# A change to a kernel

A Trainium2 kernel in Tile for eight cores. Each change is traced through the code before it is run; then its result is given, and at the end why.

## The inputs

From the reference program:

~~~python
kernel_name = 'mk_conv_seq_d1_conv_nhwc256_79adce'
def setup_float32(seed: int = 0):
    np.random.seed(seed)
    _w = jnp.asarray
    def _rec_inputs():
        import jax
        import jax.numpy as jnp
        _gk = jax.random.key(0)
        x = -0.0002928 + 1 * jax.random.normal(jax.random.fold_in(_gk, 1), (4, 64, 64, 256), jnp.float32)
        return x
    x = _rec_inputs()
    def _L0_conv_setup():
        import jax, jax.numpy as jnp
        import numpy as np
        key = jax.random.key(0)
        ks = jax.random.split(key, 8)
        B, W, H, C = (4, 64, 64, 256)
        C2 = C // 2
        s = 0.05
        x = jax.random.normal(ks[0], (B, W, H, C), dtype=jnp.float32)
        Wq = jax.random.normal(ks[1], (C, C2), dtype=jnp.float32) * s
        bq = jax.random.normal(ks[2], (C2,), dtype=jnp.float32) * s
        Wk = jax.random.normal(ks[3], (C, C2), dtype=jnp.float32) * s
        bk = jax.random.normal(ks[4], (C2,), dtype=jnp.float32) * s
        Wv = jax.random.normal(ks[5], (C, C), dtype=jnp.float32) * s
        bv = jax.random.normal(ks[6], (C,), dtype=jnp.float32) * s
        gamma = jnp.array([0.5], dtype=jnp.float32)
        return {'x': x, 'Wq': Wq, 'bq': bq, 'Wk': Wk, 'bk': bk, 'Wv': Wv, 'bv': bv, 'gamma': gamma}
    _L0_conv_all = _L0_conv_setup()
    _L0_conv_in = {k: v for k, v in _L0_conv_all.items() if k in ('Wq', 'bq', 'Wk', 'bk', 'Wv', 'bv', 'gamma', )}
    del _L0_conv_all
    return {
        "x": x,
        "L0_conv_Wq": _L0_conv_in["Wq"],
        "L0_conv_bq": _L0_conv_in["bq"],
        "L0_conv_Wk": _L0_conv_in["Wk"],
        "L0_conv_bk": _L0_conv_in["bk"],
        "L0_conv_Wv": _L0_conv_in["Wv"],
        "L0_conv_bv": _L0_conv_in["bv"],
        "L0_conv_gamma": _L0_conv_in["gamma"],
    }
def setup_inputs():
    return {k: jnp.asarray(v).astype(jnp.bfloat16) for k, v in setup_float32(0).items()}
~~~

## The kernel

This version passes the check below.

~~~python
from contextlib import ExitStack
from concourse import bass, masks, mybir
from concourse import replica_groups as RG
from concourse.libnrt import PhysicalAddress
F32 = mybir.dt.float32
I32 = mybir.dt.int32
BF16 = mybir.dt.bfloat16
ACTF = mybir.ActivationFunctionType
ALU = mybir.AluOpType
AX = mybir.AxisListType
ET = mybir.EngineType
CHUNKS = [(0, 512), (512, 512), (1024, 512), (1536, 256), (1792, 256)]
NP = 19
SUMLAG = 3
SPREAD = 3
S_MIN = 2.0**-80
S_MAX = 2.0**100
def input_shard_spec():
    return {"x": (("core_a", "core_b"), None, None, None)}
def _peer(arm, r):
    base = arm.logical - arm.logical % 8
    me = RG.logical_to_physical_core_id(arm.logical, arm.node_id_4)
    to = RG.logical_to_physical_core_id(base + r, arm.node_id_4)
    pa = PhysicalAddress.from_phys(to)
    mask = RG.get_dma_mask_from_physical(me, to)
    return dict(pid=pa.pnc, routing_id=arm.pa.rid, dma_engine_mask=mask)
def _n_engines(arm, src, dst):
    base = arm.logical - arm.logical % 8
    a = RG.logical_to_physical_core_id(base + src, arm.node_id_4)
    b = RG.logical_to_physical_core_id(base + dst, arm.node_id_4)
    return bin(RG.get_dma_mask_from_physical(a, b)).count("1")
def kernel(tc, ins, outs):
    nc = tc.nc
    x, out = ins["x"], outs[0]
    xf = x[:, :, :, :].flatten()
    nch = len(CHUNKS)
    h_v = nc.vector.partition_id() % 2
    slot_v = [h_v, 1 - h_v]
    h_a = nc.scalar.partition_id() % 2
    slot_a = [h_a, 1 - h_a]
    with (
        tc.sbuf_pool(name="const", bufs=1) as cp,
        tc.sbuf_pool(name="work", bufs=1) as wp,
        ExitStack() as main,
    ):
        ones = cp.tile([128, 512], BF16, name="ones")
        nc.vector.memset(ones[:], 1.0)
        one1 = cp.tile([1, 1], F32, name="one1")
        nc.vector.memset(one1[:], 1.0)
        ident = cp.tile([128, 128], BF16, name="ident")
        masks.make_identity(nc, ident[:])
        so = cp.tile([128, 2, 16, 128], BF16, name="so")
        xT = cp.tile([128, 2, 8, 2, 128], BF16, name="xT")
        xsrc = xf.rearrange("(c g k j e) -> c g k j e", c=128, g=2, k=2, j=8)
        xr = cp.tile([128, 2, 2, 1024], BF16, name="xr")
        xrsrc = xf.rearrange("(c g a k e) -> c g a k e", c=128, g=2, a=2, k=2)
        wqk = cp.tile([128, 2, 256], BF16, name="wqk")
        wv = cp.tile([128, 2, 256], BF16, name="wv")
        bqk = cp.tile([128, 256], BF16, name="bqk")
        bvt = cp.tile([128, 2], BF16, name="bvt")
        gam = cp.tile([128, 1], BF16, name="gam")
        bvf = cp.tile([128, 2], F32, name="bvf")
        gamf = cp.tile([128, 1], F32, name="gamf")
        tiny = cp.tile([128, 1], F32, name="tiny")
        nc.gpsimd.memset(tiny[:], 1e-35)
        sh = cp.tile([128, 1], F32, name="sh")
        tl = cp.tile([1, 1], F32, name="tl")
        for arm in tc.SwitchCoreId([ET.SP], n=128):
            k = arm.logical % 2
            for g in range(2):
                for j0 in range(0, 8, 4):
                    nc.sync.dma_start_transpose(
                        out=xT[:, g, j0 : j0 + 4].rearrange("p j k c -> p (j k) c"),
                        in_=xsrc[:, g, k, j0 : j0 + 4, :].rearrange("c j e -> c (j e)"),
                    )
        def load_w(dst, name):
            nc.scalar.dma_start(out=dst, in_=ins[name][:, :].rearrange("(k p) d -> p k d", p=128))
        load_w(wqk[:, :, 128:256], "L0_conv_Wk")
        nc.scalar.dma_start(out=bqk[:, 128:256], in_=ins["L0_conv_bk"][:].partition_broadcast(128))
        load_w(wqk[:, :, 0:128], "L0_conv_Wq")
        nc.scalar.dma_start(out=bqk[:, 0:128], in_=ins["L0_conv_bq"][:].partition_broadcast(128))
        load_w(wv[:], "L0_conv_Wv")
        nc.gpsimd.dma_start(
            out=bvt[:], in_=ins["L0_conv_bv"][:].rearrange("(k p) -> p k", p=128), allow_slow_non_contiguous=True
        )
        nc.gpsimd.dma_start(out=gam[:], in_=ins["L0_conv_gamma"][:].partition_broadcast(128))
        nc.scalar.activation(out=tl[:], in_=one1[:], func=ACTF.Exp)
        Q = cp.tile([128, 16, 128], BF16, name="Q")
        Ks = cp.tile([128, 128], BF16, name="Ks")
        Ko, Kr = [cp.tile([128, 2, 8, 128], BF16, name=f"K{o}") for o in "or"]
        Vo, Vr = [cp.tile([128, 2, 4, 2, 256], BF16, name=f"V{o}") for o in "or"]
        wl = CHUNKS[-1][1]
        units = [(ci, 0, 2, 0, CHUNKS[ci][1]) for ci in range(nch - 2)]
        units += [(nch - 2, g, 1, 0, CHUNKS[-2][1]) for g in range(2)]
        units += [(nch - 1, 0, 1, 0, wl), (nch - 1, 1, 1, 0, 128), (nch - 1, 1, 1, 128, 64), (nch - 1, 1, 1, 192, 64)]
        recv = [cp.tile([128, 8, gn, cw], BF16, name=f"recv{i}") for i, (_, _, gn, _, cw) in enumerate(units)]
        lim = cp.tile([128, 16], F32, name="lim")
        flag = cp.tile([128, 16], BF16, name="flag")
        fall = cp.tile([128, 8, 16], BF16, name="fall")
        fint = cp.tile([128, 1], I32, name="fint")
        def kt(rho):
            return (Kr if rho // 8 % 2 else Ko)[:, rho // 16, rho % 8, :]
        def vt(rho):
            return (Vr if rho // 16 else Vo)[:, rho // 8 % 2, rho % 8 // 2, rho % 2, :]
        Qf = Q[:].rearrange("c j d -> c (j d)")
        ov = ovs = out[:, :, :, :].rearrange("b w h c -> b (w h c)").rearrange(
            "b (c g a k n) -> c b k g a n", c=128, g=2, a=2, k=2
        )
        with tc.collective(
            replica_groups=[list(range(8))],
            shared_outs=[Kr[:], Vr[:], fall[:]] + [t[:] for t in recv],
            sems=3 + len(units),
        ) as cc, tc.manual_schedule(engines={ET.PE, ET.DVE, ET.Activation}):
            early_t, early_p = ExitStack(), ExitStack()
            tp = early_t.enter_context(tc.psum_pool(name="early_t", bufs=4))
            qp = early_p.enter_context(tc.psum_pool(name="early_p", bufs=4, side="right"))
            def ps_t(shape, dt=F32):
                return tp.tile(shape, dt, name="t", tag="t", bufs=4)
            def ps_p(shape, dt=F32):
                return qp.tile(shape, dt, name="q", tag="q", bufs=4)
            def ps_e(shape, dt=F32):
                return pe.tile(shape, dt, name="e", tag="e", bufs=2)
            def ps_a(shape, dt=F32):
                return pa.tile(shape, dt, name="a", tag="a", bufs=2)
            warm = ps_t([128, 512])
            for i in range(6):
                nc.tensor.matmul(warm[:], lhsT=ones[:, 0:128], rhs=ones[:], start=True, stop=True)
            bb = bqk[:].rearrange("c (a d) -> c a d", a=2)
            def proj(ps, g, js, c0, c1):
                for i, j in enumerate(js):
                    for k in range(2):
                        nc.tensor.matmul(
                            ps[:, i, :],
                            lhsT=xT[:, g, j, k, :],
                            rhs=wqk[:, k, c0:c1],
                            start=k == 0,
                            stop=k == 1,
                        )
            def kput(ps, g, j0, nj):
                nc.vector.tensor_tensor(
                    out=Ko[:, bass.ds(slot_v[g], 1), j0 : j0 + nj, :].rearrange("c o j d -> c (o j) d"),
                    in0=ps,
                    in1=bb[:, 1:2, :].to_broadcast([128, nj, 128]),
                    op=ALU.add,
                )
            def qput(ps, g, q):
                i0 = g * 8 + 4 * q
                nc.vector.tensor_tensor(
                    out=Q[:, i0 : i0 + 4, :], in0=ps, in1=bb[:, 0:1, :].to_broadcast([128, 4, 128]), op=ALU.add
                )
            def qproj(g, q):
                ps = ps_a([128, 4, 128])
                proj(ps, g, range(4 * q, 4 * q + 4), 0, 128)
                qput(ps[:], g, q)
            def vproj(jp, e, dve=False, alloc=ps_a):
                ps = alloc([128, 2, 256])
                for jj in range(2):
                    for k in range(2):
                        nc.tensor.matmul(
                            ps[:, jj, :],
                            lhsT=wv[:, k, e * 128 : (e + 1) * 128],
                            rhs=xT[:, :, 2 * jp + jj, k, :],
                            start=k == 0,
                            stop=k == 1,
                        )
                jl = 2 * jp % 4
                dst = Vo[:, bass.ds((slot_v if dve else slot_a)[jp // 2], 1), jl : jl + 2, e, :].rearrange(
                    "p o j c -> p (o j) c"
                )
                if dve:
                    nc.vector.tensor_scalar(
                        out=dst, in0=ps[:], scalar1=bvf[:, e : e + 1], scalar2=None, op0=ALU.add
                    )
                else:
                    nc.scalar.activation(out=dst, in_=ps[:], func=ACTF.Identity, bias=bvt[:, e : e + 1])
            def send_k():
                for arm in tc.SwitchCoreId([ET.Pool], n=128):
                    r = arm.logical % 8
                    for i in range(2):
                        cc.remote_dma(Kr[:, i], Ko[:, 1 - i], remote_sem=cc.sems[0], **_peer(arm, r ^ 1))
                    cc.wait_inc(cc.sems[0], 2 * _n_engines(arm, r ^ 1, r), acquire=[Kr[:]])
            def send_v():
                for arm in tc.SwitchCoreId([ET.Pool], n=128):
                    r = arm.logical % 8
                    for i in range(2):
                        cc.remote_dma(Vr[:, i], Vo[:, 1 - i], remote_sem=cc.sems[1], **_peer(arm, r ^ 1))
                    for a in range(2):
                        nc.gpsimd.dma_start(out=xr[:, :, a, :], in_=xrsrc[:, :, a, r % 2, :])
                    cc.wait_inc(cc.sems[1], 2 * _n_engines(arm, r ^ 1, r), acquire=[Vr[:]])
            mx = wp.tile([128, 1], BF16, name="mx")
            m1 = wp.tile([1, 1], BF16, name="m1")
            nshift = cp.tile([128, 1], F32, name="nshift")
            def kproj(g, q):
                ps = ps_p([128, 4, 128])
                proj(ps, g, range(4 * q, 4 * q + 4), 128, 256)
                kput(ps[:], g, 4 * q, 4)
                return ps
            psk = kproj(0, 0)
            psq = ps_p([128, 4, 128])
            proj(psq, 0, range(4), 0, 128)
            nc.vector.tensor_tensor(out=Ks[:], in0=psk[:, 0, :], in1=bb[:, 1, :], op=ALU.add)
            qput(psq[:], 0, 0)
            kproj(0, 1)
            psq = ps_p([128, 4, 128])
            proj(psq, 0, range(4, 8), 0, 128)
            pse = ps_t([128, 512])
            nc.tensor.matmul(pse[:], lhsT=Ks[:], rhs=Qf[:, 0:512], start=True, stop=True)
            nc.vector.reduce_max(out=mx[:], in_=pse[:], axis=AX.X)
            nc.vector.tensor_copy(out=bvf[:], in_=bvt[:])
            qput(psq[:], 0, 1)
            v00 = ps_p([128, 2, 256])
            psk = ps_p([128, 4, 128])
            proj(psk, 1, range(4), 128, 256)
            kput(psk[:], 1, 0, 4)
            vproj(0, 0, alloc=lambda shape: v00)
            vproj(0, 1, alloc=ps_t)
            psm = ps_t([1, 128], BF16)
            nc.tensor.transpose(out=psm[:], in_=mx[:], identity=ident[:])
            nc.vector.reduce_max(out=m1[:], in_=psm[:], axis=AX.X)
            psk = ps_p([128, 4, 128])
            proj(psk, 1, range(4, 8), 128, 256)
            kput(psk[:], 1, 4, 4)
            send_k()
            psb = ps_p([128, 1])
            vproj(1, 0, alloc=ps_p)
            nc.tensor.matmul(psb[:], lhsT=ones[0:1, 0:128], rhs=m1[:], start=True, stop=True)
            nc.vector.tensor_scalar(out=sh[:], in0=psb[:], scalar1=-2.0, scalar2=80.0, op0=ALU.mult, op1=ALU.add)
            nc.vector.tensor_scalar(out=nshift[:], in0=psb[:], scalar1=-1.0, scalar2=16.0, op0=ALU.mult, op1=ALU.add)
            nc.vector.tensor_tensor(out=nshift[:], in0=nshift[:], in1=sh[:], op=ALU.min)
            vproj(1, 1, True, alloc=ps_p)
            early_t.close()
            pe = main.enter_context(tc.psum_pool(name="pe", bufs=2))
            fill = [
                lambda: None,
                lambda: (vproj(2, 0, True), qproj(1, 0)),
                lambda: vproj(2, 1, True),
                lambda: vproj(3, 0, True),
                lambda: (vproj(3, 1, True), send_v()),
                lambda: qproj(1, 1),
                lambda: nc.vector.tensor_copy(out=gamf[:], in_=gam[:]),
            ]
            steps = []
            for ci, (n0, w) in enumerate(CHUNKS):
                T = 1024 // w
                for t in range(0, 32, T):
                    steps.append((ci, n0, w, T, t))
            P, acc, acs, pair, rinv = {}, {}, {}, {}, {}
            sfin = {}
            todo = []
            def emit_e(i):
                ci, n0, w, T, t = steps[i]
                ps = ps_e([128, T, w])
                for u in range(T):
                    nc.tensor.matmul(ps[:, u, :], lhsT=kt(t + u), rhs=Qf[:, n0 : n0 + w], start=True, stop=True)
                p = wp.tile([128, T, w], BF16, name="p", tag="p", bufs=NP)
                nc.scalar.activation(out=p[:], in_=ps[:], func=ACTF.Exp, bias=nshift[:, 0:1], scale=1.0)
                P[i] = p
                if t // T % 2:
                    todo.append((i + (4 if i < 12 else 0), i))
            def fold(cur, m, w, dt):
                while m > 1:
                    m //= 2
                    nxt = wp.tile([128, m, w], dt, name="part", tag=f"part{m}{dt}", bufs=1)
                    nc.vector.tensor_tensor(out=nxt[:], in0=cur[:, 0:m, :], in1=cur[:, m : 2 * m, :], op=ALU.add)
                    cur = nxt
                return cur
            def emit_adds(i):
                ci, n0, w, T, t = steps[i]
                j = t // T
                p = P[i]
                pr = wp.tile([128, T, w], BF16, name="pr", tag="pr", bufs=2)
                nc.vector.tensor_tensor(out=pr[:], in0=P[i - 1][:], in1=p[:], op=ALU.add)
                if j == 1:
                    pair[ci] = pr
                    return
                if j == 3:
                    acs[ci] = wp.tile([128, T, w], F32, name="acs", tag="acs", bufs=2)
                src = pair[ci] if j == 3 else acs[ci]
                if ci == nch - 1 and t + T >= 32 - 2 * T:
                    if t + T < 32:
                        nc.vector.tensor_tensor(out=acs[ci][:], in0=src[:], in1=pr[:], op=ALU.add)
                        early = fold(acs[ci], T, w, F32)
                        acs[ci] = early
                    else:
                        late = fold(pr, T, w, BF16)
                        sb = wp.tile([128, 1, w], BF16, name="fold", tag="fold1", bufs=2)
                        nc.vector.tensor_tensor(out=sb[:], in0=src[:], in1=late[:], op=ALU.add)
                        sfin[i + 4] = (ci, sb, w)
                    return
                nc.vector.tensor_tensor(out=acs[ci][:], in0=src[:], in1=pr[:], op=ALU.add)
                if t + T == 32:
                    cur, m = acs[ci], T
                    while m > 1:
                        m //= 2
                        nxt = wp.tile([128, m, w], BF16 if m == 1 else F32, name="fold", tag=f"fold{m}", bufs=2)
                        nc.vector.tensor_tensor(out=nxt[:], in0=cur[:, 0:m, :], in1=cur[:, m : 2 * m, :], op=ALU.add)
                        cur = nxt
                    sfin[i + (4 if ci < SPREAD else 3)] = (ci, cur, w)
            def emit_sum(ci, sb, w):
                ps = ps_e([128, 2, 512])
                nb, b0 = w // 128, CHUNKS[ci][0] // 128
                for b in range(nb):
                    nc.tensor.matmul(
                        ps[:, 1, b : b + 1], lhsT=sb[:, 0, b * 128 : (b + 1) * 128], rhs=ones[:, 0:1],
                        start=True, stop=True,
                    )
                r = wp.tile([128, w], F32, name="rinv", tag="rinv", bufs=2)
                rinv[ci] = r
                sums = lim[:, b0 : b0 + nb]
                if ci < SPREAD or ci == nch - 1:
                    nc.vector.tensor_scalar(out=sums, in0=ps[:, 1, 0:nb], scalar1=1e-35, scalar2=None, op0=ALU.add)
                else:
                    nc.scalar.activation(out=sums, in_=ps[:, 1, 0:nb], func=ACTF.Identity, bias=tiny[:, 0:1])
                col = wp.tile([128, nb], F32, name="col")
                nc.vector.reciprocal(out=col[:], in_=sums)
                if ci < SPREAD:
                    row = nc.dram_tensor(f"row{ci}", [w], F32)
                    nc.gpsimd.dma_start(
                        out=row[:].rearrange("(b p) -> p b", p=128), in_=col[:], allow_slow_non_contiguous=True
                    )
                    nc.gpsimd.dma_start(out=r[:], in_=row[:].partition_broadcast(128))
                    return
                hi = wp.tile([128, nb, 128], BF16, name="hi", tag="hi", bufs=2)
                lo = wp.tile([128, nb, 128], BF16, name="lo", tag="lo", bufs=2)
                for b in range(nb):
                    nc.vector.tensor_scalar(
                        out=hi[:, b, :], in0=ident[:], scalar1=col[:, b : b + 1], scalar2=None, op0=ALU.mult
                    )
                for b in range(nb):
                    nc.vector.scalar_tensor_tensor(
                        out=lo[:, b, :], in0=ident[:], scalar=col[:, b : b + 1], in1=hi[:, b, :],
                        op0=ALU.mult, op1=ALU.subtract,
                    )
                spread.append((i + 2, ci, hi, lo, r, w))
            spread = []
            def emit_spread():
                _, ci, hi, lo, r, w = spread.pop()
                ps = ps_e([128, 2, 512])
                nc.tensor.matmul(ps[:, 0, 0:w], lhsT=ones[:, 0:128], rhs=hi[:], start=True, stop=False)
                nc.tensor.matmul(ps[:, 0, 0:w], lhsT=ones[:, 0:128], rhs=lo[:], start=False, stop=True)
                nc.scalar.copy(out=r[:], in_=ps[:, 0, 0:w])
                if ci == nch - 1:
                    send_flag()
            def send_flag():
                ok = wp.tile([128, 2, 16], F32, name="ok")
                nc.vector.tensor_scalar(out=ok[:, 0, :], in0=lim[:], scalar1=S_MIN, scalar2=None, op0=ALU.is_ge)
                nc.vector.tensor_scalar(out=ok[:, 1, :], in0=lim[:], scalar1=S_MAX, scalar2=None, op0=ALU.is_le)
                okm = wp.tile([128, 1], F32, name="okm")
                nc.vector.tensor_reduce(out=okm[:], in_=ok[:], axis=AX.XY, op=ALU.min)
                nc.vector.tensor_scalar(
                    out=flag[:], in0=okm[:].to_broadcast([128, 16]), scalar1=0.5, scalar2=None, op0=ALU.is_lt
                )
                sem = cc.sems[2 + len(units)]
                cc.remote_dma_broadcast_einops(fall[:], flag[:], remote_sem=sem, repeat="R p f -> S p R f")
                cc.wait_inc(sem, 16, acquire=[fall[:]])
            def put_out(ui, ps, c0, w):
                ci, g0, gn, u0, _ = units[ui]
                n0 = CHUNKS[ci][0] + c0
                a0, nn = n0 // 1024, n0 % 1024
                o = wp.tile([128, gn, w], F32, name="o", tag="o", bufs=2)
                nc.vector.scalar_tensor_tensor(
                    out=o[:], in0=ps, scalar=gam[:, 0:1],
                    in1=rinv[ci][:, c0 : c0 + w].unsqueeze(1).to_broadcast([128, gn, w]),
                    op0=ALU.mult, op1=ALU.mult,
                )
                nc.vector.tensor_tensor(
                    out=recv[ui][:, 0, :, c0 - u0 : c0 - u0 + w], in0=o[:],
                    in1=xr[:, g0 : g0 + gn, a0, nn : nn + w], op=ALU.add,
                )
            def finish_unit(ui):
                ci, g0, gn, c0, w = units[ui]
                n0 = CHUNKS[ci][0] + c0
                rc = recv[ui]
                a0, nn = n0 // 1024, n0 % 1024
                put_out(ui, acc[ui][:, 0:gn, 0:w], c0, w)
                final = ui >= len(units) - 4
                for arm in tc.SwitchCoreId([ET.Pool, ET.SP] + ([ET.Activation] if final else []), n=128):
                    r = arm.logical % 8
                    if r != 0:
                        cc.remote_dma(rc[:, r], rc[:, 0], remote_sem=cc.sems[2 + ui], **_peer(arm, 0))
                    else:
                        cc.wait_inc(
                            cc.sems[2 + ui],
                            sum(_n_engines(arm, s, 0) for s in range(1, 8)),
                            acquire=[rc[:, 1:8]],
                        )
                        for g in range(gn):
                            for k in range(2):
                                eng = nc.scalar if final and k else nc.sync
                                eng.dma_start(
                                    out=ov[:, :, k, g0 + g, a0, nn : nn + w],
                                    in_=rc[:, :, g, :].rearrange("c (b k) n -> c b k n", k=2)[:, :, k, :],
                                )
            av = []
            for ui, (ci, g0, gn, c0, cw) in enumerate(units):
                av += [(i, ui, c0, cw) for i, s in enumerate(steps) if s[0] == ci]
            def emit_av(a):
                i, ui, c0, cw = av[a]
                ci, g0, gn, u0, uw = units[ui]
                T, t = steps[i][3], steps[i][4]
                if t == 0:
                    acc[ui] = ps_e([128, 2, 512]) if c0 else ps_a([128, 2, 512])
                for u in range(T):
                    for g in range(g0, g0 + gn):
                        nc.tensor.matmul(
                            acc[ui][:, g - g0, 0:cw],
                            lhsT=vt(t + u)[:, g * 128 : (g + 1) * 128],
                            rhs=P[i][:, u, c0 : c0 + cw],
                            start=(t + u == 0),
                            stop=(t + u == 31),
                        )
                if t + T == 32:
                    finish_unit(ui)
            n = len(steps)
            a = done = 0
            def advance(to):
                nonlocal a, done
                while a < len(av) and done < to:
                    done += units[av[a][1]][2] * av[a][3] / (2 * CHUNKS[units[av[a][1]][0]][1])
                    emit_av(a)
                    a += 1
            for i in range(n):
                emit_e(i)
                if i in sfin:
                    emit_sum(*sfin.pop(i))
                if i == 1:
                    early_p.close()
                    pa = main.enter_context(tc.psum_pool(name="pa", bufs=2, side="right"))
                if i < len(fill):
                    fill[i]()
                while todo and todo[0][0] <= i:
                    emit_adds(todo.pop(0)[1])
                lag = 5 if i < 12 else 6 if i < 22 else 7 if i < 32 else 8 if i < 42 else 9
                if spread and i >= spread[0][0]:
                    advance(i + 0.5 - lag)
                    emit_spread()
                advance(i + 1 - lag)
            advance(n - 9 + SUMLAG)
            emit_sum(*sfin.popitem()[1])
            advance(n - 4.5)
            emit_spread()
            advance(n)
            fm = wp.tile([128, 1], BF16, name="fm")
            nc.vector.tensor_reduce(out=fm[:], in_=fall[:], axis=AX.XY, op=ALU.max)
            psf = ps_e([1, 1])
            nc.tensor.matmul(psf[:], lhsT=fm[:], rhs=ones[:, 0:1], start=True, stop=True)
            nc.vector.tensor_scalar(out=fint[0:1, :], in0=psf[:], scalar1=0.5, scalar2=None, op0=ALU.is_gt)
        redo = nc.values_load(
            fint[0:1, 0:1], min_val=0, max_val=1, skip_runtime_bounds_check_because="a comparison's 0 or 1"
        )
        with tc.If(redo > 0):
            every = nc.dram_tensor("every", [8, 128, 2, 2048], BF16)
            xv = xr[:].rearrange("c g a (i d) -> c g (a i) d", d=128)
            with tc.For_i(0, 16, 1) as i:
                qd = wp.tile([128, 128], BF16, name="qd")
                nc.vector.tensor_copy(out=qd[:], in_=Q[:, bass.ds(i, 1), :].rearrange("c o d -> c (o d)"))
                mxs = wp.tile([128, 4], F32, name="mxs")
                sums = wp.tile([128, 4], F32, name="sums")
                nmax = wp.tile([128, 1], F32, name="nmax")
                tot = wp.tile([128, 1], F32, name="tot")
                pn = [wp.tile([128, 1024], BF16, name="p", tag="p", bufs=NP) for _ in range(4)]
                def energies(k):
                    ps = pe.tile([128, 2, 512], F32, name="e", tag="e", bufs=2)
                    for u in range(2):
                        kh = (Kr if k % 2 else Ko)[:, k // 2, 4 * u : 4 * u + 4, :].rearrange("c j d -> c (j d)")
                        nc.tensor.matmul(ps[:, u, :], lhsT=qd[:], rhs=kh, start=True, stop=True)
                    return ps
                for k in range(4):
                    nc.vector.tensor_reduce(out=mxs[:, k : k + 1], in_=energies(k)[:], axis=AX.XY, op=ALU.max)
                nc.vector.tensor_reduce(out=tot[:], in_=mxs[:], axis=AX.X, op=ALU.max)
                nc.vector.tensor_scalar(out=nmax[:], in0=tot[:], scalar1=-1.0, scalar2=None, op0=ALU.mult)
                for k in range(4):
                    nc.scalar.activation(
                        out=pn[k][:], in_=energies(k)[:].rearrange("p u m -> p (u m)"), func=ACTF.Exp,
                        bias=nmax[:, 0:1], scale=1.0, accum_out=sums[:, k : k + 1],
                    )
                rs = wp.tile([128, 1], F32, name="rs")
                nc.vector.tensor_reduce(out=tot[:], in_=sums[:], axis=AX.X, op=ALU.add)
                nc.vector.reciprocal(out=rs[:], in_=tot[:])
                for k in range(4):
                    nc.vector.tensor_scalar(
                        out=pn[k][:], in0=pn[k][:], scalar1=rs[:, 0:1], scalar2=None, op0=ALU.mult
                    )
                av = pa.tile([128, 2, 512], F32, name="a", tag="a", bufs=2)
                for k in range(4):
                    tp = pe.tile([128, 8, 128], BF16, name="e", tag="e", bufs=2)
                    for u in range(8):
                        nc.tensor.transpose(out=tp[:, u, :], in_=pn[k][:, u * 128 : (u + 1) * 128], identity=ident[:])
                    pt = wp.tile([128, 8, 128], BF16, name="p", tag="p", bufs=NP)
                    nc.scalar.copy(out=pt[:], in_=tp[:])
                    for u in range(8):
                        rho = 8 * k + u
                        for g in range(2):
                            nc.tensor.matmul(
                                av[:, g, 0:128],
                                lhsT=vt(rho)[:, g * 128 : (g + 1) * 128],
                                rhs=pt[:, u, :],
                                start=rho == 0,
                                stop=rho == 31,
                            )
                ag = wp.tile([128, 2, 128], F32, name="ag")
                nc.vector.tensor_scalar(
                    out=ag[:], in0=av[:, :, 0:128], scalar1=gamf[:, 0:1], scalar2=None, op0=ALU.mult
                )
                nc.vector.tensor_tensor(
                    out=so[:, :, bass.ds(i, 1), :].rearrange("c g o d -> c g (o d)"),
                    in0=ag[:],
                    in1=xv[:, :, bass.ds(i, 1), :].rearrange("c g o d -> c g (o d)"),
                    op=ALU.add,
                )
            sf = so.rearrange("c g i d -> c g (i d)")
            with tc.collective(replica_groups=[list(range(8))], shared_outs=[every[:]], sems=1) as c2:
                c2.remote_dma_broadcast_einops(
                    every[:], sf, remote_sem=c2.sems[0], repeat="R c g n -> S R c g n"
                )
                c2.wait_inc(c2.sems[0], 16, acquire=[every[:]])
            ea = every[:].rearrange("r c g (a n) -> r c g a n", a=2)
            for r in range(8):
                for g in range(2):
                    nc.gpsimd.dma_start(
                        out=ovs[:, r // 2, r % 2, g, :, :], in_=ea[r, :, g, :, :]
                    )
~~~

## The check

Each version is built for the chip and then run in the instruction-level simulator with its race detector on. The run must end, and the outputs must be finite and agree with the reference within bounds. A version can fail by a data race, a semaphore race, a deadlock, NaN or inf, wrong values, a read of memory that it has not written, or a refusal by the build. The simulator fills memory that was never written with NaN and refuses most reads of bytes that still belong to an earlier tile. Tile gives a tile its slot at its first write; tiles of one tag take their slots in the order in which the code first writes them, while other ready work may be reordered; a deadlock over slots is found when the kernel is built.

## Change 1, to the kernel above

~~~diff
--- before.py
+++ after.py
@@ -203,8 +203,8 @@
             kproj(0, 1)
             psq = ps_p([128, 4, 128])
             proj(psq, 0, range(4, 8), 0, 128)
-            pse = ps_t([128, 512])
-            nc.tensor.matmul(pse[:], lhsT=Ks[:], rhs=Qf[:, 0:512], start=True, stop=True)
+            pse = ps_t([128, 256])
+            nc.tensor.matmul(pse[:], lhsT=Ks[:], rhs=Qf[:, 0:256], start=True, stop=True)
             nc.vector.reduce_max(out=mx[:], in_=pse[:], axis=AX.X)
             nc.vector.tensor_copy(out=bvf[:], in_=bvt[:])
             qput(psq[:], 0, 1)
@@ -430,9 +430,8 @@
                     fill[i]()
                 while todo and todo[0][0] <= i:
                     emit_adds(todo.pop(0)[1])
-                lag = 5 if i < 12 else 6 if i < 22 else 7 if i < 32 else 8 if i < 42 else 9
+                lag = 5 if i < 12 else 6 if i < 22 else 7 if i < 32 else 8 if i < 42 else 9 if i < 58 else 8.5
                 if spread and i >= spread[0][0]:
-                    advance(i + 0.5 - lag)
                     emit_spread()
                 advance(i + 1 - lag)
             advance(n - 9 + SUMLAG)
~~~

### Trace

1. The diff, in order.
 - `pse = ps_t([128, 256])`: tag "t", 1 KiB of fp32 per partition instead of 2 KiB.
 - The energy sample matmul reads `Qf[:, 0:256]` instead of 0:512; `reduce_max` reads the narrower `pse`.
 - `lag` becomes 8.5 for i >= 58, which alters how many AV matmuls are issued at each step.
 - `advance(i + 0.5 - lag)` before `emit_spread()` is gone; this touches tag "e", `rinv`, `acc` and the PE/DVE order.

2. Is the smaller sample fully written and legal? `pse` is [128, 256], and `Ks` [128,128] against rhs [128,256] fills all of it with start=True. `Qf[:, 0:256]` is `Q[:, 0:2, :]`, written by `qput(psq[:], 0, 0)` on j 0..3 before it. Tag "t" still contains `warm` at 2 KiB, so the slots stay one bank each and their order is unchanged. The Trainium skill's page on PSUM limits an output to one bank; 1 KiB fits.

3. Does the shift stay safe? m is now the largest of 128 x 256 energies. Entries of q and k have variance about 256 * 0.0025 = 0.64, so an energy has deviation near sqrt(128) * 0.64 = 7.2. The maximum of 65536 samples is about 33; of 32768 it is about 31 or 32. `nshift` is min(16 - m, 80 - 2m), about -16. The greatest energy on a core, perhaps 45 to 50, gives exp near e^34, and sums stay below S_MAX = 2^100 (e^69). A row with maximum 12 gives about e^-4, far above 2^-80. The shift cancels in numerator and sum. The redo branch stays untaken, and `nshift` is fully written as before.

4. Counts for the schedule. Chunks 0..2 have T=2, 16 steps each: 0..47. Chunks 3 and 4 have T=4, 8 steps each: 48..55 and 56..63, so n=64. Increments of `done`: units 0..2 add 1 per item (to 48), units 3, 4 and 5 add 0.5 (to 52, 56, 60), unit 6 adds 0.25 (to 62), units 7 and 8 add 0.125 (to 63 and 64). All are exact binary fractions.

5. New targets: i=57 gives 49, i=58 gives 50.5, i=59 gives 51.5, i=60 gives 52.5, i=63 gives 55.5. Is every `P` present? At i=58 the last unit 3 item uses step 52. At i=63 unit 4 has seven items, to step 54. Both were emitted earlier.

6. Can `finish_unit(3)` read `rinv[3]` before its write? The last add of chunk 3 is step 55 and sets `sfin[58]`. `emit_sum` at i=58 appends (60, ...). At i=60 `done` enters at 51.5, from i=59. The removed call would have asked for 60.5 - 8.5 = 52, which would have finished unit 3 before the spread; with it gone, `emit_spread()` comes first, `nc.scalar.copy(out=r[:], ...)` writes the row, and only `advance(52.5)` reaches 52 and calls `put_out(3)`. The write precedes the read.

7. Other spread: only ci 3 spreads inside the loop. Chunk 4's sum is key 67, popped after the loop; `advance(58)`, the sum, `advance(59.5)`, the spread and `advance(64)` keep their targets. Unit 5 finishes at 60, after `rinv[4]` is written.

8. Can tag "e" block? At i=60 the spread's `ps_e` comes after `emit_e(60)` and needs the slot of step 59, freed by exp 59, already in Activation's order. Its matmuls need `hi` and `lo`, emitted on DVE at i=58, ahead of anything waiting for later PE work. Then the copy on Activation frees it. Units 7 and 8, which hold "e" slots, start at 62 and 63, after the last `emit_e` and the last spread.

9. Tag "a": unit 4 starts at i=60 right after unit 3 closes; its slot was unit 2's, read by `put_out(2)` at i=56. Unit 5 starts after the loop in unit 3's slot. Tag "p": step 63 takes step 44's slot, whose AV was issued when `done` passed 45, by i=53. For tag "p" a shorter lag only frees slots earlier. `rinv` with two slots: row 3 replaces row 1, last read at 32.

10. Semaphores: `finish_unit(3)` stays at i=60 and unit 4 stays after the loop, so sends and waits keep their order and counts; tile tracking supplies the rest.

11. Forecast: the riskiest access is `put_out(3)` reading `rinv[3]` at i=60. It is closed by `emit_spread()` standing before `advance(i + 1 - lag)` with `done` at 51.5. No fault was found.

Verdict before the run: it passes the check (chance of passing: 93 in 100).

### Result

The version passed the check.

## Why change 1 passed

A near version read memory that it had not written, or went out of bounds:

~~~text
concourse.bass_interp.WorkerFailure: Worker process crashed during simulation: 1 (exit code 1), 2 (exit code 1), 3 (exit code 1), 4 (exit code 1), 5 (exit code 1), 6 (exit code 1), 7 (exit code 1), 8 (exit code 1)
Worker 1 raised RuntimeError: Attempt to read data for sbuf tensor rinv_3105 (id: 150) accessed memory that's potentially conflicting with
- rinv_2420 (line 307, id: 104)
(The other workers' errors are in this exception's `raised`, and on stderr.)
~~~

From that version to this one:

~~~diff
--- before.py
+++ after.py
@@ -433,5 +433,4 @@
                 lag = 5 if i < 12 else 6 if i < 22 else 7 if i < 32 else 8 if i < 42 else 9 if i < 58 else 8.5
                 if spread and i >= spread[0][0]:
-                    advance(i + 0.5 - lag)
                     emit_spread()
                 advance(i + 1 - lag)
~~~

The sensitive order is writing `rinv[3]` before `put_out` reads it. `emit_sum` for chunk 3 runs at i=58 and only allocates `r`. The row is written at i=60 by `nc.scalar.copy(out=r[:], in_=ps[:, 0, 0:w])` inside `emit_spread()`. After i=59, `done` is 59 + 1 - 8.5 = 51.5. Unit 3 closes at 48 + 8 × 0.5 = 52, so its last item must come after the spread. Here `emit_spread()` is called first, and only then `advance(i + 1 - lag)` goes to 52.5.

The near version kept `advance(i + 0.5 - lag)` before the spread. With lag 8.5 its target is exactly 52, so the last item and `finish_unit(3)` were emitted while `rinv[3]` had no write. Its message names a read of `rinv_3105` that conflicts with `rinv_2420`. With `bufs=2` on tag "rinv", the older tile is likely row 1, whose slot row 3 would take. With lag 9 the original kernel's early call stopped at 51.5, which protected the same line. The rule, that a tile gets its slot at its first write and most reads of bytes still belonging to an earlier tile are refused, comes from the check's statement and the message.

On a chip. No chip run of this version is shown, and a pass in the simulator leaves that open.

The trace in hindsight. The forecast was right. Step 6 decided it: `done` enters i=60 at 51.5, the spread writes the row, and the target 52.5 comes after; it also worked out that the removed call would have asked for 52. Step 9's "last read at 32" holds as a value of `done`; the loop index there is 39. The energy maxima in step 3 are estimates, so it rested on a guess; the pass settles that the outputs are within bounds with the smaller sample, without showing the actual maxima or whether the redo branch ran. The slot doubts of steps 8 and 9 are settled for the build and simulator.

To carry over. When a pipeline lag changes by a fraction, recompute the progress counter at each step where a helper writes a row that a unit's closing code reads, and check that the closing threshold is not reached before the helper is emitted.
